# First full version of the fused two-layer graph kernel: five hand-synchronised engine programs, split-precision aggregation, and a triangular second pass over the adjacency

A Trainium2 kernel in raw Bass, reviewed for correctness before it was run.

## The reference

~~~python
import numpy as np
import jax
import jax.numpy as jnp
def _softmax(x, axis=-1):
    return jax.nn.softmax(x, axis=axis)
def _gelu(x):
    return jax.nn.gelu(x, approximate=True)
def _silu(x):
    return jax.nn.silu(x)
def _sigmoid(x):
    return jax.nn.sigmoid(x)
def _layernorm(x, axis=-1, eps=1e-05):
    m = jnp.mean(x, axis=axis, keepdims=True)
    v = jnp.var(x, axis=axis, keepdims=True)
    return (x - m) / jnp.sqrt(v + eps)
def _scatter_add(tgt, idx, src, axis=0):
    return tgt.at[idx].add(src)
def _segment_sum(src, seg, n):
    return jax.ops.segment_sum(src, seg, n)
kernel_name = 'mk_adj_preln_d2_adj_r2_bf4812'
def setup_inputs(seed: int=0):
    np.random.seed(seed)
    _w = jnp.asarray
    def _rec_inputs():
        import jax
        import jax.numpy as jnp
        _gk = jax.random.key(seed)
        x = -0.0005207 + 1.001 * jax.random.normal(jax.random.fold_in(_gk, 1), (8192, 128), jnp.float32)
        _a = jax.random.bernoulli(jax.random.fold_in(_gk, 2), 0.00195312, (8192, 8192))
        _a = jnp.logical_or(_a, jnp.swapaxes(_a, -1, -2))
        _a = jnp.logical_or(_a, jnp.eye(8192, dtype=bool))
        _af = _a.astype(jnp.float32)
        _af = _af * jax.random.uniform(jax.random.fold_in(_gk, 3), (8192, 8192), jnp.float32, 0.05, 1)
        adj = _af
        return (x, adj)
    x, adj = _rec_inputs()
    def _L0_gnn_setup():
        import jax, jax.numpy as jnp
        import numpy as np
        ALPHA = 0.1
        N, F = (8192, 128)
        key = jax.random.key(seed)
        k1, k2, k3 = jax.random.split(key, 3)
        x = jax.random.normal(k1, (N, F), dtype=jnp.float32)
        adj = jax.random.uniform(k2, (N, N), dtype=jnp.float32)
        h = jax.random.normal(k3, (N, F), dtype=jnp.float32)
        return {'x': x, 'adj': adj, 'h': h}
    _L0_gnn_all = _L0_gnn_setup()
    _L0_gnn_in = {k: v for k, v in _L0_gnn_all.items() if k in ('h',)}
    del _L0_gnn_all
    def _L1_gnn_setup():
        import jax, jax.numpy as jnp
        import numpy as np
        N, DIM = (8192, 128)
        def _gru_cell(x, h, W_ih, W_hh, b_ih, b_hh):
            gi = x @ W_ih.T + b_ih
            gh = h @ W_hh.T + b_hh
            i_r, i_z, i_n = jnp.split(gi, 3, axis=-1)
            h_r, h_z, h_n = jnp.split(gh, 3, axis=-1)
            r = jax.nn.sigmoid(i_r + h_r)
            z = jax.nn.sigmoid(i_z + h_z)
            n = jnp.tanh(i_n + r * h_n)
            return (1.0 - z) * n + z * h
        key = jax.random.key(seed)
        ks = jax.random.split(key, 8)
        states = jax.random.normal(ks[0], (N, DIM), dtype=jnp.float32)
        adj = jax.random.uniform(ks[1], (N, N), dtype=jnp.float32)
        s = 1.0 / np.sqrt(DIM)
        W_msg = jax.random.uniform(ks[2], (DIM, DIM), minval=-s, maxval=s, dtype=jnp.float32)
        b_msg = jax.random.uniform(ks[3], (DIM,), minval=-s, maxval=s, dtype=jnp.float32)
        W_ih = jax.random.uniform(ks[4], (3 * DIM, DIM), minval=-s, maxval=s, dtype=jnp.float32)
        W_hh = jax.random.uniform(ks[5], (3 * DIM, DIM), minval=-s, maxval=s, dtype=jnp.float32)
        b_ih = jax.random.uniform(ks[6], (3 * DIM,), minval=-s, maxval=s, dtype=jnp.float32)
        b_hh = jax.random.uniform(ks[7], (3 * DIM,), minval=-s, maxval=s, dtype=jnp.float32)
        return {'states': states, 'adj': adj, 'W_msg': W_msg, 'b_msg': b_msg, 'W_ih': W_ih, 'W_hh': W_hh, 'b_ih': b_ih, 'b_hh': b_hh}
    _L1_gnn_all = _L1_gnn_setup()
    _L1_gnn_in = {k: v for k, v in _L1_gnn_all.items() if k in ('W_msg', 'b_msg', 'W_ih', 'W_hh', 'b_ih', 'b_hh')}
    del _L1_gnn_all
    return {'x': x, 'adj': adj, 'L0_gnn_h': _L0_gnn_in['h'], 'L1_gnn_W_msg': _L1_gnn_in['W_msg'], 'L1_gnn_b_msg': _L1_gnn_in['b_msg'], 'L1_gnn_W_ih': _L1_gnn_in['W_ih'], 'L1_gnn_W_hh': _L1_gnn_in['W_hh'], 'L1_gnn_b_ih': _L1_gnn_in['b_ih'], 'L1_gnn_b_hh': _L1_gnn_in['b_hh']}
def reference(x, adj, L0_gnn_h, L1_gnn_W_msg, L1_gnn_b_msg, L1_gnn_W_ih, L1_gnn_W_hh, L1_gnn_b_ih, L1_gnn_b_hh):
    import jax
    import jax.numpy as jnp
    def _L0_gnn_ref(x, adj, h):
        import jax, jax.numpy as jnp
        import numpy as np
        ALPHA = 0.1
        N, F = (8192, 128)
        return (1.0 - ALPHA) * (adj @ x) + ALPHA * h
    def _L1_gnn_ref(states, adj, W_msg, b_msg, W_ih, W_hh, b_ih, b_hh):
        import jax, jax.numpy as jnp
        import numpy as np
        N, DIM = (8192, 128)
        def _gru_cell(x, h, W_ih, W_hh, b_ih, b_hh):
            gi = x @ W_ih.T + b_ih
            gh = h @ W_hh.T + b_hh
            i_r, i_z, i_n = jnp.split(gi, 3, axis=-1)
            h_r, h_z, h_n = jnp.split(gh, 3, axis=-1)
            r = jax.nn.sigmoid(i_r + h_r)
            z = jax.nn.sigmoid(i_z + h_z)
            n = jnp.tanh(i_n + r * h_n)
            return (1.0 - z) * n + z * h
        agg = adj @ states
        msg = jax.nn.relu(agg @ W_msg.T + b_msg)
        return _gru_cell(msg, states, W_ih, W_hh, b_ih, b_hh)
    h = jnp.maximum(_layernorm(x, axis=-1), 0.0)
    x = x + _L0_gnn_ref(h, adj, L0_gnn_h)
    h = jnp.maximum(_layernorm(x, axis=-1), 0.0)
    x = x + _L1_gnn_ref(h, adj, L1_gnn_W_msg, L1_gnn_b_msg, L1_gnn_W_ih, L1_gnn_W_hh, L1_gnn_b_ih, L1_gnn_b_hh)
    return x
_drawn_inputs = setup_inputs
def setup_inputs(seed=0):
    import zlib
    import numpy as np
    out = dict(_drawn_inputs(seed))
    spreads = {}
    factors = {'L0_gnn_h': 3.516,
     'L1_gnn_b_msg': 55.502,
     'L1_gnn_W_hh': 3.674,
     'L1_gnn_b_ih': 22.98,
     'L1_gnn_b_hh': 30.311}
    for name, (base, spread) in spreads.items():
        noise = np.random.default_rng([zlib.crc32(name.encode()), seed]).standard_normal(out[name].shape)
        drawn = base * np.exp(spread * noise) if base else spread * noise
        out[name] = jnp.asarray(drawn.astype(out[name].dtype))
    for name, factor in factors.items():
        out[name] = (out[name] * factor).astype(out[name].dtype)
    return out
~~~

## The kernel

A first version; none has passed the check yet.

The kernel runs both pre-norm graph layers in one program. Every fp32 operand is split into an fp32r high part and a remainder, and three matmuls form each product. During the first pass over `adj`, layer 1 is accumulated for each 512-row chunk, and layer 2 takes the blocks whose normalised states already exist, so the second pass reads only the remaining 136 blocks. DMA, splitting, matmul, evacuation and the GRU cell are pipelined over four raw slots and two split slots with explicit semaphores.

~~~python
from contextlib import ExitStack
import concourse.bass as bass
from concourse import mybir
FP32 = mybir.dt.float32
FP32R = mybir.dt.float32r
ALU = mybir.AluOpType
ACT = mybir.ActivationFunctionType
P = 128
N = 8192
CH = 512
JT = 4
NC = N // CH
GW = JT * CH
RAW = 4
SPL = 2
HW = JT * P
NA = NC * NC
NB = NC * (NC + 1) // 2
ALPHA = 0.1
EPS = 1e-5
MSG, I_R, I_Z, I_N, H_R, H_Z, H_N = range(7)
def gnn_program(nc, adj, x_rows, x_cols, h_cols, weights, biases, identity, out):
    x2_spill = nc.dram_tensor("x2_spill", (NC, P, CH), FP32).ap()
    part_spill = nc.dram_tensor("part_spill", (NC, P, CH), FP32).ap()
    ctx = ExitStack()
    with ctx:
        at = [-(-nc.sbuf_base // 64) * 64]
        def place(name, shape, dtype=FP32, offset=None):
            size = 4
            for n in shape[1:]:
                size *= n
            if offset is None:
                offset, at[0] = at[0], at[0] + -(-size // 64) * 64
            return nc.alloc_sbuf_tensor_at(name, shape, dtype, offset=offset)
        h1_at = at[0]
        h1_hi = place("h1_hi", [P, NC, HW], FP32R)
        h1_lo = place("h1_lo", [P, NC, HW], FP32R)
        h2_hi = place("h2_hi", [P, NC, HW], FP32R)
        h2_lo_at = at[0]
        h2_lo = place("h2_lo", [P, NC, HW], FP32R)
        x_in = place("x_in", [P, NC, HW], offset=h2_lo_at)
        raw = place("raw", [P, RAW, GW])
        adj_hi = place("adj_hi", [P, SPL, GW], FP32R)
        adj_lo = place("adj_lo", [P, SPL, GW], FP32R)
        ident = place("ident", [P, P])
        bias = place("bias", [P, 7])
        gate_bias = place("gate_bias", [P, 2])
        parts = place("parts", [P, 2, JT, 6])
        moments = place("moments", [P, 2, JT, 2])
        var_eps = place("var_eps", [P, 2, JT])
        rstd = place("rstd", [P, 2, JT])
        power = place("power", [P, JT])
        epsilon = place("epsilon", [P, JT])
        tenth = place("tenth", [P, 1])
        carrier = place("carrier", [P, 1])
        xc_in = place("xc_in", [P, CH])
        hc_in = place("hc_in", [P, CH])
        x_mix = place("x_mix", [P, CH])
        x2 = place("x2", [P, CH])
        normed = place("normed", [P, HW])
        part_out = place("part_out", [P, CH])
        assert at[0] <= nc.sbuf_usable_end
        at[0] = h1_at
        w_raw = place("w_raw", [P, 7, P])
        w_hi = place("w_hi", [P, 7, P], FP32R)
        w_lo = place("w_lo", [P, 7, P], FP32R)
        part_in = place("part_in", [P, CH])
        agg = place("agg", [P, CH])
        agg_hi = place("agg_hi", [P, CH], FP32R)
        agg_lo = place("agg_lo", [P, CH], FP32R)
        msg = place("msg", [P, CH])
        msg_hi = place("msg_hi", [P, CH], FP32R)
        msg_lo = place("msg_lo", [P, CH], FP32R)
        h2_sum = place("h2_sum", [P, HW])
        state = place("state", [P, CH])
        state_hi = place("state_hi", [P, CH], FP32R)
        state_lo = place("state_lo", [P, CH], FP32R)
        reset = place("reset", [P, CH])
        update = place("update", [P, CH])
        new = place("new", [P, CH])
        pre_a = place("pre_a", [P, CH])
        pre_b = place("pre_b", [P, CH])
        diff = place("diff", [P, CH])
        mixed = place("mixed", [P, CH])
        gru = place("gru", [P, CH])
        x2_in = place("x2_in", [P, CH])
        result = place("result", [P, CH])
        assert at[0] <= h1_at + 2 * 4 * NC * HW
        def bank(name, shape):
            return ctx.enter_context(nc.psum_tensor(name, shape, FP32))
        acc = bank("acc", [P, 2 * CH])
        acc2 = bank("acc2", [P, CH])
        turned = bank("turned", [P, CH])
        g_r = bank("g_r", [P, CH])
        g_z = bank("g_z", [P, CH])
        g_in = bank("g_in", [P, CH])
        g_hn = bank("g_hn", [P, CH])
        def sem(name):
            return ctx.enter_context(nc.semaphore(name))
        x_landed = [sem(f"x_landed{i}") for i in range(4)]
        raw_landed = [sem(f"raw_landed{i}") for i in range(RAW)]
        const_landed = sem("const_landed")
        cols_landed = sem("cols_landed")
        cols_used = sem("cols_used")
        power_set = sem("power_set")
        hi_ready = sem("hi_ready")
        lo_ready = sem("lo_ready")
        adj_used = sem("adj_used")
        parts_ready = sem("parts_ready")
        moments_ready = sem("moments_ready")
        eps_added = sem("eps_added")
        rstd_ready = sem("rstd_ready")
        normed_ready = sem("normed_ready")
        h_hi_ready = sem("h_hi_ready")
        h_ready = sem("h_ready")
        mix_half = sem("mix_half")
        mix_ready = sem("mix_ready")
        x2_ready = sem("x2_ready")
        x2_stored = sem("x2_stored")
        x2_turned = sem("x2_turned")
        part_ready = sem("part_ready")
        part_stored = sem("part_stored")
        w_landed = sem("w_landed")
        w_hi_ready = sem("w_hi_ready")
        w_ready = sem("w_ready")
        bias_ready = sem("bias_ready")
        part_landed = sem("part_landed")
        zero_set = sem("zero_set")
        sum_ready = sem("sum_ready")
        state_turned = sem("state_turned")
        state_out = sem("state_out")
        state_hi_ready = sem("state_hi_ready")
        state_ready = sem("state_ready")
        agg_out = sem("agg_out")
        agg_hi_ready = sem("agg_hi_ready")
        agg_ready = sem("agg_ready")
        msg_done = sem("msg_done")
        msg_out = sem("msg_out")
        msg_hi_ready = sem("msg_hi_ready")
        msg_ready = sem("msg_ready")
        gates_done = sem("gates_done")
        reset_ready = sem("reset_ready")
        update_ready = sem("update_ready")
        pre_a_ready = sem("pre_a_ready")
        pre_ready = sem("pre_ready")
        new_ready = sem("new_ready")
        diff_ready = sem("diff_ready")
        mixed_ready = sem("mixed_ready")
        gru_ready = sem("gru_ready")
        x2_landed = sem("x2_landed")
        result_ready = sem("result_ready")
        out_stored = sem("out_stored")
        def row(t, k):
            return t[k] if isinstance(k, int) else t[bass.ds(k, 1)].rearrange("o p n -> (o p) n")
        def group(table, k):
            return table[:, k, :] if isinstance(k, int) else table[:, bass.ds(k, 1), :].rearrange("p o n -> p (o n)")
        block = ctx.enter_context(nc.Block())
        @block.sync
        def _(sp):
            def load_x(q):
                sp.dma_start(x_in[:, q, :], x_rows[q]).then_inc(x_landed[q % 4], 16)
            def load_block(c, q):
                if not isinstance(c, int) or q >= RAW:
                    sp.wait_ge(lo_ready, NC * c + q - RAW + 1)
                sp.dma_start(raw[:, q % RAW, :], adj[NC * c + NC - 1 - q]).then_inc(raw_landed[q % RAW], 16)
            def load_cols(c):
                if not isinstance(c, int):
                    sp.wait_ge(mix_ready, c)
                sp.dma_start(xc_in[:, :], row(x_cols, c)).then_inc(cols_landed, 16)
                sp.dma_start(hc_in[:, :], row(h_cols, c)).then_inc(cols_landed, 16)
            def store_x2(k):
                sp.wait_ge(x2_ready, k + 1)
                sp.dma_start(row(x2_spill, k), x2[:, :]).then_inc(x2_stored, 16)
            def store_part(k):
                sp.wait_ge(part_ready, k)
                sp.dma_start(row(part_spill, k), part_out[:, :]).then_inc(part_stored, 16)
            for q in range(4):
                load_x(q)
            for q in range(NC):
                load_block(0, q)
                if q >= 4:
                    load_x(q)
            load_cols(0)
            sp.dma_start(ident[:, :], identity).then_inc(const_landed, 16)
            sp.dma_start(bias[:, :], biases).then_inc(const_landed, 16)
            with sp.Fori(1, NC) as c:
                for q in range(NC):
                    load_block(c, q)
                    if q == 6:
                        store_x2(c - 1)
                        with sp.If(c >= 2):
                            store_part(c - 1)
                    if q == 8:
                        load_cols(c)
            store_x2(NC - 1)
            store_part(NC - 1)
            sp.wait_ge(adj_used, NA)
            sp.dma_start(w_raw[:, :, :], weights).then_inc(w_landed, 16)
            block_reg = sp.alloc_register("block_reg")
            sp.reg_mov(block_reg, 0)
            with sp.Fori(0, NB // RAW) as m4:
                for u in range(RAW):
                    b = sp.snap(block_reg)
                    sp.wait_ge(lo_ready, NA + RAW * m4 + u - RAW + 1)
                    sp.dma_start(raw[:, u, :], adj[bass.ds(b, 1)].rearrange("o p n -> (o p) n"))\
                      .then_inc(raw_landed[u], 16)
                    r = b // NC
                    sp.reg_mov(block_reg, b + 1 + r * ((b + 1 - (NC - 1) * r) // NC))
        @block.gpsimd
        def _(pool):
            pool.memset(power[:, :], -0.5).then_inc(power_set, 1)
            pool.memset(epsilon[:, :], EPS).then_inc(power_set, 1)
            pool.memset(tenth[:, :], ALPHA).then_inc(power_set, 1)
            def inverse_deviation(n, b):
                pool.wait_ge(moments_ready, n + 1)
                pool.tensor_tensor(var_eps[:, b, :], moments[:, b, :, 1], epsilon[:, :], ALU.add).then_inc(eps_added, 1)
                pool.wait_ge(eps_added, n + 1)
                pool.tensor_tensor(rstd[:, b, :], var_eps[:, b, :], power[:, :], ALU.pow).then_inc(rstd_ready, 1)
            def mix(c):
                if not isinstance(c, int):
                    pool.wait_ge(x2_ready, c)
                pool.wait_ge(cols_landed, 32 * (c + 1))
                pool.tensor_tensor(x_mix[:, :], hc_in[:, :], tenth[:, 0:1].to_broadcast([P, CH]), ALU.mult)\
                    .then_inc(mix_half, 1)
                pool.wait_ge(mix_half, c + 1)
                pool.tensor_tensor(x_mix[:, :], x_mix[:, :], xc_in[:, :], ALU.add).then_inc(mix_ready, 1)
            pool.wait_ge(power_set, 3)
            for q in range(NC):
                inverse_deviation(q, q % 2)
            mix(0)
            with pool.Fori(1, NC) as c:
                inverse_deviation(NC + c - 1, 0)
                mix(c)
            inverse_deviation(2 * NC - 1, 0)
            pool.wait_ge(adj_used, NA)
            pool.memset(part_in[:, :], 0.0).then_inc(zero_set, 1)
            pool.wait_ge(h_ready, 2 * NC)
            def sum_state(k):
                hi = group(h2_hi, k).bitcast(FP32)
                lo = group(h2_lo, k).bitcast(FP32)
                if not isinstance(k, int):
                    pool.wait_ge(state_turned, k)
                pool.tensor_tensor(h2_sum[:, :], hi, lo, ALU.add).then_inc(sum_ready, 1)
            sum_state(0)
            with pool.Fori(1, NC) as k:
                sum_state(k)
        @block.scalar
        def _(act):
            def hi_part(g, slot, turn):
                act.wait_ge(raw_landed[slot], 16 * turn)
                if not isinstance(g, int) or g >= SPL:
                    act.wait_ge(adj_used, g - SPL + 1)
                act.activation(adj_hi[:, slot % SPL, :], raw[:, slot, :], ACT.Copy).then_inc(hi_ready, 1)
            def h_hi(n, table, k):
                act.wait_ge(normed_ready, n + 1)
                to = table[:, k, :] if isinstance(k, int) else \
                    table[:, bass.ds(k, 1), :].rearrange("p o n -> p (o n)")
                act.activation(to, normed[:, :], ACT.Relu).then_inc(h_hi_ready, 1)
            def part_evac(k):
                act.wait_ge(adj_used, NC * (k + 1))
                act.wait_ge(part_stored, 16 * (k - 1))
                act.activation(part_out[:, :], acc2[:, :], ACT.Copy).then_inc(part_ready, 1)
            h_hi(0, h1_hi, 0)
            for q in range(NC):
                hi_part(q, q % RAW, q // RAW + 1)
                if q + 1 < NC:
                    h_hi(q + 1, h1_hi, q + 1)
            def chunk(c):
                for q in range(NC):
                    hi_part(NC * c + q, q % RAW, (NC // RAW) * c + q // RAW + 1)
                    if q == 0:
                        if isinstance(c, int):
                            if c >= 2:
                                part_evac(c - 1)
                        else:
                            part_evac(c - 1)
                    if q == (1 if isinstance(c, int) else 3):
                        h_hi(NC + c - 1, h2_hi, c - 1)
            chunk(1)
            with act.Fori(2, NC) as c:
                chunk(c)
            part_evac(NC - 1)
            h_hi(2 * NC - 1, h2_hi, NC - 1)
            act.wait_ge(x2_stored, 16 * NC)
            act.wait_ge(part_stored, 16 * (NC - 1))
            act.wait_ge(w_landed, 16)
            act.activation(w_hi[:, :, :], w_raw[:, :, :], ACT.Copy).then_inc(w_hi_ready, 1)
            def load_part(k):
                act.dma_start(part_in[:, :], row(part_spill, k)).then_inc(part_landed, 16)
            def load_x2(k):
                if not isinstance(k, int) or k:
                    act.wait_ge(result_ready, k)
                act.dma_start(x2_in[:, :], row(x2_spill, k)).then_inc(x2_landed, 16)
            def store_result(k):
                act.wait_ge(result_ready, k + 1)
                act.dma_start(row(out, k), result[:, :]).then_inc(out_stored, 16)
            def agg_part(k):
                act.wait_ge(agg_out, k + 1)
                if not isinstance(k, int) or k:
                    act.wait_ge(msg_done, k)
                act.activation(agg_hi[:, :], agg[:, :], ACT.Copy).then_inc(agg_hi_ready, 1)
            def msg_part(k):
                act.wait_ge(msg_done, k + 1)
                act.activation(msg[:, :], acc2[:, :], ACT.Relu, bias=bias[:, MSG:MSG + 1]).then_inc(msg_out, 1)
                act.wait_ge(msg_out, k + 1)
                if not isinstance(k, int) or k:
                    act.wait_ge(gates_done, k)
                act.activation(msg_hi[:, :], msg[:, :], ACT.Copy).then_inc(msg_hi_ready, 1)
            def gates(k):
                act.wait_ge(gates_done, k + 1)
                act.activation(reset[:, :], g_r[:, :], ACT.Sigmoid, bias=gate_bias[:, 0:1]).then_inc(reset_ready, 1)
                act.activation(update[:, :], g_z[:, :], ACT.Sigmoid, bias=gate_bias[:, 1:2]).then_inc(update_ready, 1)
                act.wait_ge(pre_ready, k + 1)
                act.activation(new[:, :], pre_b[:, :], ACT.Tanh, bias=bias[:, I_N:I_N + 1]).then_inc(new_ready, 1)
            def state_part(k):
                act.wait_ge(state_turned, k + 1)
                if not isinstance(k, int) or k:
                    act.wait_ge(diff_ready, k)
                    act.wait_ge(gates_done, k)
                act.activation(state[:, :], turned[:, :], ACT.Copy).then_inc(state_out, 1)
                act.activation(state_hi[:, :], turned[:, :], ACT.Copy).then_inc(state_hi_ready, 1)
            last_reg = act.alloc_register("act_last")
            before_reg = act.alloc_register("act_before")
            first_reg = act.alloc_register("act_first")
            stored_reg = act.alloc_register("act_stored")
            act.reg_mov(stored_reg, 0)
            act.reg_mov(last_reg, 0)
            act.reg_mov(before_reg, 0)
            act.reg_mov(first_reg, NC)
            with act.Fori(0, NB // RAW) as m4:
                for u in range(RAW):
                    m = RAW * m4 + u
                    hi_part(NA + m, u, NA // RAW + m4 + 1)
                    with act.If(m == act.snap(first_reg)):
                        with act.If(act.snap(last_reg) >= 1):
                            msg_part(act.snap(before_reg))
                            load_x2(act.snap(before_reg))
                        k = act.snap(last_reg)
                        agg_part(k)
                        load_part(k + 1)
                    with act.If(m == act.snap(first_reg) + 1):
                        with act.If(act.snap(last_reg) >= 2):
                            store_result(act.snap(stored_reg))
                            act.reg_mov(stored_reg, act.snap(stored_reg) + 1)
                        with act.If(act.snap(last_reg) >= 1):
                            gates(act.snap(before_reg))
                        k = act.snap(last_reg)
                        state_part(k)
                        act.reg_mov(first_reg, act.snap(first_reg) + NC - 1 - k)
                        act.reg_mov(before_reg, k)
                        act.reg_mov(last_reg, k + 1)
            store_result(NC - 4)
            gates(NC - 3)
            state_part(NC - 2)
            msg_part(NC - 2)
            load_x2(NC - 2)
            agg_part(NC - 1)
            store_result(NC - 3)
            gates(NC - 2)
            state_part(NC - 1)
            msg_part(NC - 1)
            load_x2(NC - 1)
            store_result(NC - 2)
            gates(NC - 1)
            store_result(NC - 1)
            act.wait_ge(out_stored, 16 * NC)
        @block.vector
        def _(dve):
            def lo_part(g, slot):
                dve.wait_ge(hi_ready, g + 1)
                dve.tensor_tensor(adj_lo[:, slot % SPL, :], raw[:, slot, :], adj_hi[:, slot % SPL, :].bitcast(FP32),
                                  ALU.subtract).then_inc(lo_ready, 1)
            def statistics(n, rows, b):
                for t in range(JT):
                    last = dve.bn_stats(parts[:, b, t, :], rows[:, t * P:(t + 1) * P])
                last.then_inc(parts_ready, 1)
                dve.wait_ge(parts_ready, n + 1)
                dve.memset(carrier[:, :], 0.0)
                for t in range(JT):
                    last = dve.bn_aggr(moments[:, b, t, :], parts[:, b, t, :])
                last.then_inc(moments_ready, 1)
            def normalise(n, rows, b):
                dve.wait_ge(rstd_ready, n + 1)
                for t in range(JT):
                    last = dve.tensor_scalar(normed[:, t * P:(t + 1) * P], rows[:, t * P:(t + 1) * P],
                                             moments[:, b, t, 0:1], rstd[:, b, t:t + 1], ALU.subtract, ALU.mult)
                last.then_inc(normed_ready, 1)
            def h_lo(n, hi_table, lo_table, k):
                dve.wait_ge(h_hi_ready, n + 1)
                if isinstance(k, int):
                    hi, lo = hi_table[:, k, :], lo_table[:, k, :]
                else:
                    hi = hi_table[:, bass.ds(k, 1), :].rearrange("p o n -> p (o n)")
                    lo = lo_table[:, bass.ds(k, 1), :].rearrange("p o n -> p (o n)")
                dve.scalar_tensor_tensor(lo, normed[:, :], 0.0, hi.bitcast(FP32), ALU.max, ALU.subtract)\
                    .then_inc(h_ready, 1)
            def statistics_x(q):
                dve.wait_ge(x_landed[q % 4], 16 * (q // 4 + 1))
                statistics(q, x_in[:, q, :], q % 2)
            statistics_x(0)
            statistics_x(1)
            normalise(0, x_in[:, 0, :], 0)
            for q in range(NC):
                h_lo(q, h1_hi, h1_lo, q)
                lo_part(q, q % RAW)
                if q + 2 < NC:
                    statistics_x(q + 2)
                if q + 1 < NC:
                    normalise(q + 1, x_in[:, q + 1, :], (q + 1) % 2)
            def x2_evac(k):
                dve.wait_ge(adj_used, NC * (k + 1))
                dve.wait_ge(mix_ready, k + 1)
                if not isinstance(k, int) or k:
                    dve.wait_ge(x2_stored, 16 * k)
                src = acc[:, CH * (k % 2):CH * (k % 2) + CH] if isinstance(k, int) else \
                    acc[:, bass.ds(CH * (k % 2), CH)]
                dve.scalar_tensor_tensor(x2[:, :], src, 1.0 - ALPHA, x_mix[:, :], ALU.mult, ALU.add)\
                    .then_inc(x2_ready, 1)
            def x2_statistics(k):
                dve.wait_ge(x2_turned, k + 1)
                statistics(NC + k, turned[:, :], 0)
            def chunk(c):
                early = isinstance(c, int)
                for q in range(NC):
                    lo_part(NC * c + q, q % RAW)
                    if q == 0:
                        x2_evac(c - 1)
                    if q == 1:
                        x2_statistics(c - 1)
                    if q == (1 if early else 2):
                        normalise(NC + c - 1, turned[:, :], 0)
                    if q == (1 if early else 3):
                        h_lo(NC + c - 1, h2_hi, h2_lo, c - 1)
            chunk(1)
            with dve.Fori(2, NC) as c:
                chunk(c)
            x2_evac(NC - 1)
            x2_statistics(NC - 1)
            normalise(2 * NC - 1, turned[:, :], 0)
            h_lo(2 * NC - 1, h2_hi, h2_lo, NC - 1)
            dve.wait_ge(const_landed, 32)
            dve.tensor_tensor(gate_bias[:, :], bias[:, I_R:I_Z + 1], bias[:, H_R:H_Z + 1], ALU.add)\
                .then_inc(bias_ready, 1)
            dve.wait_ge(w_hi_ready, 1)
            dve.tensor_tensor(w_lo[:, :, :], w_raw[:, :, :], w_hi[:, :, :].bitcast(FP32), ALU.subtract)\
                .then_inc(w_ready, 1)
            def agg_evac(k, blocks_done):
                dve.wait_ge(adj_used, blocks_done)
                if isinstance(k, int):
                    src = acc[:, CH * (k % 2):CH * (k % 2) + CH]
                else:
                    src = acc[:, bass.ds(CH * (k % 2), CH)]
                dve.wait_ge(zero_set, 1)
                dve.wait_ge(part_landed, 16 * k)
                dve.tensor_tensor(agg[:, :], src, part_in[:, :], ALU.add).then_inc(agg_out, 1)
                dve.wait_ge(agg_hi_ready, k + 1)
                dve.tensor_tensor(agg_lo[:, :], agg[:, :], agg_hi[:, :].bitcast(FP32), ALU.subtract)\
                    .then_inc(agg_ready, 1)
            def msg_split(k):
                dve.wait_ge(msg_hi_ready, k + 1)
                dve.tensor_tensor(msg_lo[:, :], msg[:, :], msg_hi[:, :].bitcast(FP32), ALU.subtract)\
                    .then_inc(msg_ready, 1)
            def combine(k):
                dve.wait_ge(reset_ready, k + 1)
                dve.scalar_tensor_tensor(pre_a[:, :], g_hn[:, :], bias[:, H_N:H_N + 1], reset[:, :],
                                         ALU.add, ALU.mult).then_inc(pre_a_ready, 1)
                dve.wait_ge(pre_a_ready, k + 1)
                dve.tensor_tensor(pre_b[:, :], pre_a[:, :], g_in[:, :], ALU.add).then_inc(pre_ready, 1)
                dve.wait_ge(new_ready, k + 1)
                dve.tensor_tensor(diff[:, :], state[:, :], new[:, :], ALU.subtract).then_inc(diff_ready, 1)
                dve.wait_ge(diff_ready, k + 1)
                dve.wait_ge(update_ready, k + 1)
                dve.tensor_tensor(mixed[:, :], diff[:, :], update[:, :], ALU.mult).then_inc(mixed_ready, 1)
                dve.wait_ge(mixed_ready, k + 1)
                dve.tensor_tensor(gru[:, :], mixed[:, :], new[:, :], ALU.add).then_inc(gru_ready, 1)
                dve.wait_ge(gru_ready, k + 1)
                dve.wait_ge(x2_landed, 16 * (k + 1))
                dve.wait_ge(out_stored, 16 * k)
                dve.tensor_tensor(result[:, :], gru[:, :], x2_in[:, :], ALU.add).then_inc(result_ready, 1)
            def state_split(k):
                dve.wait_ge(state_hi_ready, k + 1)
                dve.tensor_tensor(state_lo[:, :], state[:, :], state_hi[:, :].bitcast(FP32), ALU.subtract)\
                    .then_inc(state_ready, 1)
            last_reg = dve.alloc_register("dve_last")
            before_reg = dve.alloc_register("dve_before")
            first_reg = dve.alloc_register("dve_first")
            dve.reg_mov(last_reg, 0)
            dve.reg_mov(before_reg, 0)
            dve.reg_mov(first_reg, NC)
            with dve.Fori(0, NB // RAW) as m4:
                for u in range(RAW):
                    m = RAW * m4 + u
                    lo_part(NA + m, u)
                    with dve.If(m == dve.snap(first_reg)):
                        with dve.If(dve.snap(last_reg) >= 1):
                            msg_split(dve.snap(before_reg))
                        agg_evac(dve.snap(last_reg), NA + m)
                    with dve.If(m == dve.snap(first_reg) + 1):
                        with dve.If(dve.snap(last_reg) >= 1):
                            combine(dve.snap(before_reg))
                        k = dve.snap(last_reg)
                        state_split(k)
                        dve.reg_mov(first_reg, dve.snap(first_reg) + NC - 1 - k)
                        dve.reg_mov(before_reg, k)
                        dve.reg_mov(last_reg, k + 1)
            combine(NC - 3)
            state_split(NC - 2)
            msg_split(NC - 2)
            agg_evac(NC - 1, NA + NB)
            combine(NC - 2)
            state_split(NC - 1)
            msg_split(NC - 1)
            combine(NC - 1)
        @block.tensor
        def _(pe):
            def product(to, w_hi, w_lo, m_hi, m_lo, start):
                pe.matmul(to, w_hi, m_hi, start=start, stop=False, skip_group_check=True)
                pe.matmul(to, w_lo, m_hi, start=False, stop=False, skip_group_check=True)
                return pe.matmul(to, w_hi, m_lo, start=False, stop=False, skip_group_check=True)
            def aggregate(to, hi_table, lo_table, q, moving, start):
                for t in range(JT):
                    tile = slice(t * P, (t + 1) * P)
                    last = product(to, hi_table[:, q, tile], lo_table[:, q, tile], *moving(t), start and t == 0)
                return last
            def static_slot(slot):
                return lambda t: (adj_hi[:, slot, t * CH:(t + 1) * CH], adj_lo[:, slot, t * CH:(t + 1) * CH])
            def turn(src, ready, count, done):
                pe.wait_ge(ready, count)
                for t in range(JT):
                    last = pe.transpose(turned[:, t * P:(t + 1) * P], src[:, t * P:(t + 1) * P], ident[:, :])
                last.then_inc(done, 1)
            pe.wait_ge(const_landed, 32)
            for q in range(NC):
                pe.wait_ge(h_ready, q + 1)
                pe.wait_ge(lo_ready, q + 1)
                aggregate(acc[:, 0:CH], h1_hi, h1_lo, q, static_slot(q % SPL), q == 0).then_inc(adj_used, 1)
            with pe.Fori(1, NC) as c:
                bank1 = pe.snap(CH * (c % 2))
                for q in range(NC):
                    pe.wait_ge(lo_ready, NC * c + q + 1)
                    def layer1():
                        return aggregate(acc[:, bass.ds(bank1, CH)], h1_hi, h1_lo, q, static_slot(q % SPL), q == 0)
                    def layer2():
                        pe.wait_ge(h_ready, NC + q + 1)
                        return aggregate(acc2[:, :], h2_hi, h2_lo, q, static_slot(q % SPL), q == 0)
                    if q == 0:
                        layer1()
                        turn(x2, x2_ready, c, x2_turned)
                        pe.wait_ge(part_ready, c - 1)
                        layer2().then_inc(adj_used, 1)
                    else:
                        with pe.If(c > q):
                            layer2()
                        layer1().then_inc(adj_used, 1)
            turn(x2, x2_ready, NC, x2_turned)
            def gates(k):
                pe.wait_ge(state_ready, k + 1)
                if not isinstance(k, int) or k:
                    pe.wait_ge(result_ready, k)
                    pe.wait_ge(update_ready, k)
                for to, w in ((g_r, H_R), (g_z, H_Z), (g_hn, H_N)):
                    product(to[:, :], w_hi[:, w, :], w_lo[:, w, :], state_hi[:, :], state_lo[:, :], True)
                pe.wait_ge(msg_ready, k + 1)
                for to, w in ((g_r, I_R), (g_z, I_Z), (g_in, I_N)):
                    last = product(to[:, :], w_hi[:, w, :], w_lo[:, w, :], msg_hi[:, :], msg_lo[:, :], w == I_N)
                last.then_inc(gates_done, 1)
            def message(k):
                pe.wait_ge(agg_ready, k + 1)
                if not isinstance(k, int) or k:
                    pe.wait_ge(msg_out, k)
                product(acc2[:, :], w_hi[:, MSG, :], w_lo[:, MSG, :], agg_hi[:, :], agg_lo[:, :], True)\
                    .then_inc(msg_done, 1)
            def turn_state(k):
                if not isinstance(k, int) or k:
                    pe.wait_ge(state_hi_ready, k)
                turn(h2_sum, sum_ready, k + 1, state_turned)
            pe.wait_ge(part_ready, NC - 1)
            done_reg = pe.alloc_register("pe_done")
            last_reg = pe.alloc_register("pe_last")
            before_reg = pe.alloc_register("pe_before")
            pe.reg_mov(done_reg, 0)
            pe.reg_mov(last_reg, 0)
            pe.reg_mov(before_reg, 0)
            with pe.Fori(0, NC) as c:
                done = pe.snap(done_reg)
                acc_at = pe.snap(CH * (c % 2))
                slots = [pe.snap(GW * ((done + i) % 2)) for i in range(2)]
                def block_of(q):
                    j = NC - 1 - q
                    pe.wait_ge(h_ready, NC + q + 1)
                    pe.reg_mov(done_reg, pe.snap(done_reg) + 1)
                    pe.wait_ge(lo_ready, NA + pe.snap(done_reg))
                    hi, lo = (a[:, :, :].rearrange("p s n -> p (s n)") for a in (adj_hi, adj_lo))
                    at = slots[j % 2]
                    aggregate(acc[:, bass.ds(acc_at, CH)], h2_hi, h2_lo, q,
                              lambda t: (hi[:, bass.ds(at + t * CH, CH)], lo[:, bass.ds(at + t * CH, CH)]), j == 0)\
                        .then_inc(adj_used, 1)
                block_of(NC - 1)
                with pe.If(c >= 1):
                    with pe.If(c >= 2):
                        gates(pe.snap(before_reg))
                    pe.wait_ge(w_ready, 1)
                    message(pe.snap(last_reg))
                    turn_state(pe.snap(last_reg))
                for q in range(NC - 2, -1, -1):
                    with pe.If(c <= q):
                        block_of(q)
                pe.reg_mov(before_reg, pe.snap(last_reg))
                pe.reg_mov(last_reg, c)
            gates(NC - 2)
            message(NC - 1)
            turn_state(NC - 1)
            gates(NC - 1)
def kernel(x, adj, L0_gnn_h, L1_gnn_W_msg, L1_gnn_b_msg, L1_gnn_W_ih, L1_gnn_W_hh, L1_gnn_b_ih, L1_gnn_b_hh):
    import numpy as np
    import concourse.bacc as bacc
    from concourse.bass_utils import run_bass_kernel_spmd
    a = np.asarray
    blocks = a(adj).reshape(NC, CH, NC, JT, P).transpose(0, 2, 4, 3, 1)[:, ::-1].reshape(NA, P, GW)
    arrays = {
        "adj_in": blocks,
        "x_rows_in": a(x).reshape(NC, JT, P, P).transpose(0, 2, 1, 3).reshape(NC, P, HW),
        "x_cols_in": a(x).reshape(NC, CH, P).transpose(0, 2, 1),
        "h_cols_in": a(L0_gnn_h).reshape(NC, CH, P).transpose(0, 2, 1),
        "weights_in": np.concatenate([a(L1_gnn_W_msg), a(L1_gnn_W_ih), a(L1_gnn_W_hh)], 0).reshape(7, P, P).transpose(2, 0, 1),
        "biases_in": np.concatenate([a(L1_gnn_b_msg), a(L1_gnn_b_ih), a(L1_gnn_b_hh)], 0).reshape(7, P).transpose(1, 0),
        "identity_in": np.eye(P, dtype=np.float32),
    }
    arrays = {name: np.ascontiguousarray(v) for name, v in arrays.items()}
    nc = bacc.Bacc("TRN2", target_bir_lowering=False, num_devices=1)
    args = [nc.dram_tensor(name, v.shape, FP32, kind="ExternalInput").ap() for name, v in arrays.items()]
    out = nc.dram_tensor("out_cols", (NC, P, CH), FP32, kind="ExternalOutput").ap()
    gnn_program(nc, *args, out)
    r = run_bass_kernel_spmd(nc, [arrays], core_ids=[0])
    return np.ascontiguousarray(a(r.results[0]["out_cols"]).transpose(0, 2, 1).reshape(N, P))
~~~

## The check

The check is the build for the chip, then a run in the instruction-level simulator with its race detector on. The run must end, and the outputs must be finite and agree with the reference within bounds. The ways it can end:

A. it passes
B. a data race: two accesses to the same memory (SBUF, PSUM or DRAM) that nothing orders, a PSUM bank conflict among them
C. a semaphore race: a wait that different increments can meet, or an increment or clear that is not ordered with a wait and can change what the wait sees
D. deadlock or hang: instructions wait on each other for ever, whether the build finds the cycle, the simulator stops, or the run times out
E. NaN or inf turns up in an output or on the way
F. wrong values: finite, but they differ from the reference by more than the check allows
G. a read of memory that was never written or still holds another tile's data, or an access out of bounds
H. the build refuses the kernel: no space, an operand or instruction that the hardware rules do not allow, or a check of the builder such as low-precision accumulation
I. the chip stops the program with an error

## The review, before the run

**Start-up order of constants against the block pipeline (least trusted).** PE begins with `pe.wait_ge(const_landed, 32)`, ahead of its first `aggregate`. SP issues the two DMAs that raise `const_landed` (`ident`, `bias`) only after the whole `for q in range(NC): load_block(0, q)` loop and `load_cols(0)`. That loop throttles itself: for q >= 4 it waits `lo_ready >= q - 3`.

With numbers:
- SP loads blocks 0 to 5. At q = 6 it waits for `lo_ready >= 3`, which is `lo_part(2)`.
- `lo_part(2)` waits for `hi_ready >= 3`, which is `hi_part(2)` on ACT.
- `hi_part(2)` has g >= SPL, so it waits for `adj_used >= 1`.
- `adj_used` is raised only by PE, which still waits for `const_landed >= 32`.
- SP issues those two DMAs only after q = 15.

SP, DVE, ACT and PE form a closed cycle. Four raw slots and two split slots cannot cover sixteen blocks, and no other instruction raises `const_landed`. The constants are not needed that early: `ident` is first used in `turn` and `bias` after pass A.

**A second cycle behind it, at c = 2.** Only `chunk(1)` is static on ACT and DVE. From c = 2, `h_hi` and `h_lo` sit at q == 3, after the split of that block.
- PE at c = 2, q = 1 takes `pe.If(c > q)` and waits for `h_ready >= 18` before raising `adj_used` to 34.
- The 18th `h_ready` comes from `h_lo(17)`, which needs `h_hi(17)`. ACT reaches that only after `hi_part(35)`.
- `hi_part(35)` waits for `adj_used >= 34`.

This closes again. At c = 3 the state is needed only at q = 2, while `hi_part(51)` needs `adj_used >= 50` (q = 0 and 1), so later chunks pass.

**Checked and found safe**
- `raw`: a reload waits for `lo_part(g-4)`. Both readers are covered, because `lo_part` follows `hi_part` through `hi_ready`.
- `adj_hi`/`adj_lo`: slot g%2 is rewritten after `adj_used >= g-1`. PE's own `lo_ready` wait covers DVE's read of `adj_hi`.
- `x_landed[q % 4]`: load q is issued after `lo_ready >= q-3`, and DVE has consumed load q-4 by then. No two increments compete.
- `normed`, `moments`, `rstd`: h_lo's wait on `h_hi_ready` and normalise's wait on `rstd_ready` order their reuse.
- `x_in` over `h2_lo`: the first `h2_lo` write comes after all sixteen `normalise` calls.
- `acc` halves are separate banks. PE's `turn` waits for `x2_ready >= c`, so bank (c-1)%2 is evacuated before chunk c+1 starts on it.
- `acc2`: `pe.wait_ge(part_ready, c - 1)` precedes the new start; `part_stored` guards `part_out`.
- `x2`, `turned`, `x_mix`, `xc_in`: `x2_stored`, `x2_turned`, `x2_ready` and `mix_ready` close each reuse in pass A.

**Space.** The four state tables take 128 KiB, `raw` 32 KiB and the splits 32 KiB. With about 13.3 KiB of small tensors the total is about 205.3 KiB per partition. The Trainium skill's SBUF page gives about 208 KiB usable. The overlay in the h1 region needs 53,760 of 65,536 bytes. PSUM uses exactly eight banks, and every matmul output fits one.

**Layout.** The host reverses q, and `adj[NC * c + NC - 1 - q]` undoes that. Weights are transposed for `lhsT.T @ rhs`.

**Numerics.** Three of the four split products are kept, and only lo·lo is dropped. That error is small. Bias sums for the r and z gates match the reference, and `H_N` stays inside the reset product as it should.

**Build.** The dynamic index `adj[NC * c + ...]` does not use the `bass.ds` form found elsewhere, and there are many register expressions. A refusal is possible, but no rule shown forbids them.

Before the first stall only statistics, normalisation, splitting and loads run, and their orderings close. The likely first failure is that the run stops with every engine waiting.

A 2%, B 3%, C 1%, D 87%, E 0.5%, F 1%, G 0.5%, H 4.5%, I 0.5%

Forecast: D.

## The result

The version deadlocked.

~~~text
DeadlockException: Deadlock detected!
simulate(): machine quiescent with 31 timeline(s) still parked — deadlock:
  core 0 I-116: parked on SemWait { wait: SyncWait { sync_type: semaphore, id: 113, ant_name: Some("lo_ready"), wait_mode: sem_ge_imm, wait_value: Some(3), wait_reg: None }, receive_overhead_ns: 0 }
  core 0 I-1389: parked on SemWait { wait: SyncWait { sync_type: semaphore, id: 112, ant_name: Some("hi_ready"), wait_mode: sem_ge_imm, wait_value: Some(3), wait_reg: None }, receive_overhead_ns: 7 }
  core 0 I-1391: parked on DeviceAcquire { device: Engine { engine: DVE, component: WAIT_STAGE }, role: OTHER, parts: DeviceParts { mask: 65535, mode: 0 } }
  core 0 I-1392: parked on DeviceAcquire { device: Engine { engine: DVE, component: WAIT_STAGE }, role: OTHER, parts: DeviceParts { mask: 65535, mode: 0 } }
  core 0 I-1393: parked on DeviceAcquire { device: Engine { engine: DVE, component: WAIT_STAGE }, role: OTHER, parts: DeviceParts { mask: 65535, mode: 0 } }
  core 0 I-1394: parked on DeviceAcquire { device: Engine { engine: DVE, component: WAIT_STAGE }, role: OTHER, parts: DeviceParts { mask: 65535, mode: 0 } }
  core 0 I-1396: parked on DeviceAcquire { device: Engine { engine: DVE, component: WAIT_STAGE }, role: OTHER, parts: DeviceParts { mask: 65535, mode: 0 } }
  core 0 I-1397: parked on DeviceAcquire { device: Engine { engine: DVE, component: WAIT_STAGE }, role: OTHER, parts: DeviceParts { mask: 65535, mode: 0 } }
  core 0 I-1398: parked on DeviceAcquire { device: Engine { engine: DVE, component: WAIT_STAGE }, role: OTHER, parts: DeviceParts { mask: 65535, mode: 0 } }
  core 0 I-1399: parked on DeviceAcquire { device: Engine { engine: DVE, component: WAIT_STAGE }, role: OTHER, parts: DeviceParts { mask: 65535, mode: 0 } }
  core 0 I-1404: parked on DeviceAcquire { device: Engine { engine: DVE, component: ISSUE_QUEUE }, role: OTHER, parts: DeviceParts { mask: 65535, mode: 0 } }
  core 0 I-2294: parked on SemWait { wait: SyncWait { sync_type: semaphore, id: 108, ant_name: Some("const_landed"), wait_mode: sem_ge_imm, wait_value: Some(32), wait_reg: None }, receive_overhead_ns: 12 }
  core 0 I-450: parked on SemWait { wait: SyncWait { sync_type: semaphore, id: 116, ant_name: Some("moments_ready"), wait_mode: sem_ge_imm, wait_value: Some(5), wait_reg: None }, receive_overhead_ns: 35 }
  core 0 I-452: parked on DeviceAcquire { device: Engine { engine: Pool, component: WAIT_STAGE }, role: OTHER, parts: DeviceParts { mask: 65535, mode: 0 } }
  core 0 I-454: parked on DeviceAcq
~~~

## The repair

A later version passed the same check. Against the failing version:

~~~diff
--- before.py
+++ after.py
@@ -277,7 +277,8 @@
                     if q == (1 if isinstance(c, int) else 3):
                         h_hi(NC + c - 1, h2_hi, c - 1)
             chunk(1)
-            with act.Fori(2, NC) as c:
+            chunk(2)
+            with act.Fori(3, NC) as c:
                 chunk(c)
             part_evac(NC - 1)
             h_hi(2 * NC - 1, h2_hi, NC - 1)
@@ -380,6 +381,8 @@
                     last = dve.bn_aggr(moments[:, b, t, :], parts[:, b, t, :])
                 last.then_inc(moments_ready, 1)
             def normalise(n, rows, b):
+                if not isinstance(n, int) or n:
+                    dve.wait_ge(h_ready, n)
                 dve.wait_ge(rstd_ready, n + 1)
                 for t in range(JT):
                     last = dve.tensor_scalar(normed[:, t * P:(t + 1) * P], rows[:, t * P:(t + 1) * P],
@@ -432,7 +435,8 @@
                     if q == (1 if early else 3):
                         h_lo(NC + c - 1, h2_hi, h2_lo, c - 1)
             chunk(1)
-            with dve.Fori(2, NC) as c:
+            chunk(2)
+            with dve.Fori(3, NC) as c:
                 chunk(c)
             x2_evac(NC - 1)
             x2_statistics(NC - 1)
@@ -451,6 +455,7 @@
                 else:
                     src = acc[:, bass.ds(CH * (k % 2), CH)]
                 dve.wait_ge(zero_set, 1)
+                dve.wait_ge(agg_ready, k)
                 dve.wait_ge(part_landed, 16 * k)
                 dve.tensor_tensor(agg[:, :], src, part_in[:, :], ALU.add).then_inc(agg_out, 1)
                 dve.wait_ge(agg_hi_ready, k + 1)
@@ -472,6 +477,7 @@
                 dve.wait_ge(update_ready, k + 1)
                 dve.tensor_tensor(mixed[:, :], diff[:, :], update[:, :], ALU.mult).then_inc(mixed_ready, 1)
                 dve.wait_ge(mixed_ready, k + 1)
+                dve.wait_ge(result_ready, k)
                 dve.tensor_tensor(gru[:, :], mixed[:, :], new[:, :], ALU.add).then_inc(gru_ready, 1)
                 dve.wait_ge(gru_ready, k + 1)
                 dve.wait_ge(x2_landed, 16 * (k + 1))
@@ -529,11 +535,11 @@
                 for t in range(JT):
                     last = pe.transpose(turned[:, t * P:(t + 1) * P], src[:, t * P:(t + 1) * P], ident[:, :])
                 last.then_inc(done, 1)
-            pe.wait_ge(const_landed, 32)
             for q in range(NC):
                 pe.wait_ge(h_ready, q + 1)
                 pe.wait_ge(lo_ready, q + 1)
                 aggregate(acc[:, 0:CH], h1_hi, h1_lo, q, static_slot(q % SPL), q == 0).then_inc(adj_used, 1)
+            pe.wait_ge(const_landed, 32)
             with pe.Fori(1, NC) as c:
                 bank1 = pe.snap(CH * (c % 2))
                 for q in range(NC):
~~~

## Which parts matter

Each of these was run through the same check:

- the repair without its part at lines 454 to 454 (from `dve.wait_ge(part_landed, 16 * k)`) of the failing version: passed the check
- the repair without its part at lines 475 to 475 (from `dve.tensor_tensor(gru[:, :], mixed[:, :], new[:, :], ALU.add).then_inc`) of the failing version: passed the check
- only the part of the repair at lines 532 to 537 (from `pe.wait_ge(const_landed, 32)`) of the failing version: failed with a data race ("RaceCondition: Single-core race (core 0) / WRITE(normed_72) without proper synchronization with prior op READ(normed_72) which is DVE instruction #233, but this WRITE is only synchronized with DVE instructions through #232. / Prior Instruction I-1627 : DVE TensorScalarPtr wait:S[h_hi_ready]>=15 out=[dt.float32r@h1_lo_50_set+7168:[[8192, 128], [1, 512]]] in=[dt.float32@normed_72_set:[[512, 128], [1, 512]], 0, dt.float32@h1_hi_49_set+7168:[[8192, 128], [1, 512]]] op0=AluOpType.max reverse0=False op1=AluOpType.subtract reverse1=False apply_transpose=False i")
- the repair without its part at lines 383 to 383 (from `dve.wait_ge(rstd_ready, n + 1)`) of the failing version: failed with a data race ("RaceCondition: Single-core race (core 0) / WRITE(normed_72) without proper synchronization with prior op READ(normed_72) which is DVE instruction #233, but this WRITE is only synchronized with DVE instructions through #232. / Prior Instruction I-1680 : DVE TensorScalarPtr wait:S[h_hi_ready]>=15 out=[dt.float32r@h1_lo_50_set+7168:[[8192, 128], [1, 512]]] in=[dt.float32@normed_72_set:[[512, 128], [1, 512]], 0, dt.float32@h1_hi_49_set+7168:[[8192, 128], [1, 512]]] op0=AluOpType.max reverse0=False op1=AluOpType.subtract reverse1=False apply_transpose=False i")
- only the part of the repair at lines 280 to 280 (from `with act.Fori(2, NC) as c:`) of the failing version: deadlocked, as before
- only the part of the repair at lines 383 to 383 (from `dve.wait_ge(rstd_ready, n + 1)`) of the failing version: deadlocked, as before

## Why

**The fault.** The lines are the placement of `pe.wait_ge(const_landed, 32)` and the position of the two constant DMAs on SP.

Code order on each engine:
- PE: `pe.wait_ge(const_landed, 32)` stands before the first block loop. The first `aggregate(...).then_inc(adj_used, 1)` comes after it.
- SP: `load_block(0, q)` runs for q = 0 to 15, then `load_cols(0)`, and only then the `ident` and `bias` DMAs that raise `const_landed`.
- ACT: `hi_part(q, ...)` in order. From g = 2 it waits for `adj_used >= g - SPL + 1`.
- DVE: `lo_part(q, ...)` in order, each waiting for `hi_ready >= g + 1`.

SP's wait is `q - RAW + 1`, so q = 4 and 5 need `lo_ready` 1 and 2, which arrive. At q = 6 SP needs 3, the message's `lo_ready` wait. The third `lo_ready` is `lo_part(2)`, which needs `hi_ready` 3, the message's second wait. The third `hi_ready` is `hi_part(2)`, which needs `adj_used >= 1`. PE would raise that after its `const_landed >= 32`, also in the message, and SP has not yet reached the DMAs that satisfy it.

Pool's `moments_ready >= 5` is a victim: DVE finished `statistics_x(0)` to `statistics_x(3)` and is stuck before the fifth. The printed list is cut off, so ACT's `adj_used` wait is read from the code.

**What removes it.** The repair moves the `const_landed` wait behind PE's first block loop. That loop uses neither `ident` nor `bias`; `turn` first needs `ident` inside the `Fori`. This is a cure. With that part alone the run got past the stall and failed later with a race on `normed`.

**The race behind it.** The prior read writes `h1_lo` at element offset 7168 = 14 × 512, so it is `h_lo(14)`. Counting DVE instructions agrees: 9 + 9 + 4 before the loop, then 15 in each of trips 0 to 13, gives 232, and `h_lo(14)` is #233. The racing write is `normalise(15)`.

In trips 0 to 13 the `parts_ready` wait inside `statistics_x(q + 2)` orders `h_lo(q)` before `normalise(q + 1)`. Trip 14 has no statistics. Its `rstd_ready >= 16` goes back to `statistics_x(15)` in trip 13, before `h_lo(14)`. The added `dve.wait_ge(h_ready, n)` supplies the missing order. Without that part the repair fails with the same race, so it is necessary. Alone it still deadlocked.

**`chunk(2)` on ACT and DVE.** By the code, the failing version has another cycle at c = 2. PE at q = 1 waits for `h_ready >= 18` before it raises `adj_used` to 34. `h_hi(17)` on ACT stands after `hi_part(35)`, which waits for `adj_used >= 34`. The static `chunk(2)` puts `h_hi(17)` and `h_lo(17)` at q = 1, where the split before them needs `adj_used >= 32`, not 34. The ACT part alone deadlocked as before, because the start-up cycle comes first. The repair without `chunk(2)` was not run.

**Lines with nothing to do with it.** The repair passes without `dve.wait_ge(agg_ready, k)`, and also without `dve.wait_ge(result_ready, k)`. The code shows why. `msg_split(k - 1)` precedes `agg_evac(k)` and depends, through ACT and PE's `message(k - 1)`, on `agg_ready >= k`. `combine(k)` depends on `gates(k)`, which waits for `result_ready >= k`. Removing both together was not run.

**Not settled.** No run omits only the `const_landed` move, and no run joins that move with the `normed` wait alone.

## On a chip

The cycle lies in the program's own semaphore waits, so a chip should hang too; the Trainium skill's page on debugging hangs lists an unsatisfiable set of semaphore waits as a cause of hangs, but no chip run is shown. For the `normed` overwrite after a read on the same engine, nothing shown tells whether a chip would give wrong data.

## The review in hindsight

The forecast was right. The deciding step was to place SP's constant DMAs after the throttled sixteen-block loop and then follow `lo_ready >= 3`, `hi_ready >= 3`, `adj_used >= 1` and `const_landed >= 32` round to SP again. All but the `adj_used` link appear in the printed part of the message.

One safe line was wrong: "h_lo's wait on `h_hi_ready` and normalise's wait on `rstd_ready` order their reuse." It was assumed to hold on every trip. The `rstd_ready` chain for `normalise(q + 1)` starts at statistics issued before `h_lo(q)`. The real order came from the `parts_ready` wait in `statistics_x(q + 2)`, and `if q + 2 < NC` drops that call at q = 14, where `normalise(15)` still runs. Walking the last two trips would have shown it. It did not change the forecast, because the stall came at `lo_part(2)`.

The second cycle at c = 2 agrees with the code and with the `chunk(2)` lines of the repair, but no run isolates it.

## What to carry to other kernels

In a pipeline with few slots, list what each engine waits for before its first release of a slot, and check that the producer issues that item before its own loop throttles on that slot. A wait placed earlier than the first use of its data can close such a cycle. When a buffer's reuse is ordered only by other work in the loop body, trace the last trips, where conditional work drops out. After one stall is removed, expect the faults behind it to appear.
